# A change to a kernel

A Trainium2 kernel in Tile. Each change is traced through the code before it is run; then its result is given, and at the end why.

## The inputs

From the reference program:

~~~python
kernel_name = 'mk_gnn_preln_d4_gnn_r8_ff2d4a'
~~~

The reference program's inputs, by name, type and shape:

~~~text
x: float32 [6250, 128]
src: int32 [100000]
dst: int32 [100000]
edge_attr_32: float32 [100000, 32]
edge_attr_4: float32 [100000, 4]
edge_weight: float32 [100000]
edge_weight_n2: float32 [100000]
L0_gnn_ln_gamma: float32 [128]
L0_gnn_ln_beta: float32 [128]
L0_gnn_W_in: float32 [128, 128]
L0_gnn_b_in: float32 [128]
L0_gnn_W_u: float32 [128, 8]
L0_gnn_b_u: float32 [8]
L0_gnn_W_v: float32 [128, 8]
L0_gnn_W_ff: float32 [128, 128]
L0_gnn_b_ff: float32 [128]
L1_gnn_W: float32 [128, 128]
L1_gnn_b: float32 [128]
L1_gnn_gamma: float32 [128]
L1_gnn_beta: float32 [128]
L2_gnn_W1: float32 [128, 128]
L2_gnn_as1: float32 [128]
L2_gnn_ad1: float32 [128]
L2_gnn_b1: float32 [128]
L2_gnn_W2: float32 [128, 128]
L2_gnn_as2: float32 [128]
L2_gnn_ad2: float32 [128]
L2_gnn_b2: float32 [128]
L3_gnn_rad_W1: float32 [32, 128]
L3_gnn_rad_b1: float32 [128]
L3_gnn_rad_W2: float32 [128, 128]
L3_gnn_rad_b2: float32 [128]
L3_gnn_sph_W1: float32 [4, 128]
L3_gnn_sph_b1: float32 [128]
L3_gnn_sph_W2: float32 [128, 128]
L3_gnn_sph_b2: float32 [128]
L3_gnn_Wq: float32 [4, 32, 32]
L3_gnn_Wk: float32 [4, 32, 32]
L3_gnn_Wv: float32 [4, 32, 32]
~~~

## The kernel

This version passes the check below. Parts that the changes do not touch are left out, as marked.

~~~python
from contextlib import ExitStack
import concourse.bass as bass
import concourse.tile as tile
from concourse import mybir
from concourse._compat import with_exitstack
from concourse.masks import make_identity
F32 = mybir.dt.float32
BF16 = mybir.dt.bfloat16
F16 = mybir.dt.float16
I32 = mybir.dt.int32
U16 = mybir.dt.uint16
AF = mybir.ActivationFunctionType
# ... lines 13 to 15 left out
PSUM = bass.MemoryType.PSUM
DRAM = bass.MemoryType.DRAM
N, D, E = 6250, 128, 100000
BL, NB = 125, 50
EP, EC = 125, 800
T = 840
SP, CH = 120, 7
SC = CH * 128
SLOTS = T * 128
KL, KS = 60, 4
KE = 100
NH, HD = 8, 16
# ... lines 28 to 35 left out
def floor_(k, pool, y, shape, name):
# ... lines 37 to 43 left out
    nc.vector.tensor_scalar(up, up, 1.0, None, op0=ALU.is_ge)
    nc.vector.tensor_tensor(f, f, up, op=ALU.add)
    return f
def block_of(k, pool, ids, name):
    y = pool.tile([EP, EC], F32, name=name + "_y")
    k.nc.vector.tensor_scalar(y, ids, 0.5, 1.0 / BL, op0=ALU.add, op1=ALU.mult)
    return floor_(k, pool, y, [EP, EC], name)
def sorted_positions(k, pool, digit, bins, in_tiles, first, name):
# ... lines 52 to 54 left out
    count = pool.tile([EP, bins], F32, name=name + "_n")
    for b in range(bins):
        eq = pool.tile([EP, EC], BF16, name=name + "_eq", bufs=2)
        nc.vector.tensor_scalar(eq, d, float(b), None, op0=ALU.is_equal, op1=ALU.add,
                                accum_out=count[:, b:b + 1])
    base = pool.tile([EP, bins], F32, name=name + "_base")
    total = pool.tile([EP, bins], F32, name=name + "_tot")
    with tc.tile_pool(name=name + "_ps", bufs=1, space=PSUM) as ps:
        before = ps.tile([EP, bins], F32, name=name + "_pb")
        nc.tensor.matmul(before, lhsT=k.below[:EP, :EP], rhs=count, start=True, stop=True)
        nc.vector.tensor_copy(base, before)
        whole = ps.tile([EP, bins], F32, name=name + "_pt")
        nc.tensor.matmul(whole, lhsT=k.ones[:EP, :EP], rhs=count, start=True, stop=True)
# ... lines 68 to 73 left out
    nc.vector.tensor_tensor_scan(ends, k.ones[:EP, :bins], total, 0.0, op0=ALU.mult, op1=ALU.add)
    begins = pool.tile([EP, bins], F32, name=name + "_beg")
    nc.vector.tensor_tensor(begins, ends, total, op=ALU.subtract)
    nc.vector.tensor_scalar(begins, begins, 128.0 if in_tiles else 1.0, float(first) - 1.0,
                            op0=ALU.mult, op1=ALU.add)
    nc.vector.tensor_tensor(base, base, begins, op=ALU.add)
# ... lines 80 to 83 left out
    for b in range(bins):
        eq = pool.tile([EP, EC], BF16, name=name + "_eq", bufs=2)
        nc.vector.tensor_scalar(eq, d, float(b), None, op0=ALU.is_equal)
        run = pool.tile([EP, EC], F32, name=name + "_run", bufs=2)
        nc.vector.tensor_tensor_scan(run, eq, zero, base[:, b:b + 1], op0=ALU.add, op1=ALU.add)
# ... lines 89 to 100 left out
def scatter_pairs(k, where, pairs, table, name):
    nc, tc = k.nc, k.tc
    with tc.tile_pool(name=name, bufs=2) as p, tc.For_i(0, EC, KE) as i:
# ... lines 104 to 108 left out
def block_of_tiles(k, ends, name):
    nc, tc = k.nc, k.tc
    blk = k.keep.tile([128, T], F32, name=name + "_blk")
    row = k.keep.tile([1, T], I32, name=name + "_row")
    with tc.tile_pool(name=name, bufs=1) as p, tc.tile_pool(name=name + "_ps", bufs=1, space=PSUM) as ps:
        et = ps.tile([NB, EP], F32, name=name + "_et")
        nc.tensor.transpose(et, ends, k.ident[:EP, :EP])
# ... lines 116 to 122 stand in the diff
            nc.tensor.matmul(b, lhsT=k.ones[:NB, :], rhs=ge[:, c], start=True, stop=True)
            nc.vector.tensor_scalar(blk[:, c], b, float(NB - 1), None, op0=ALU.min)
        nc.vector.tensor_copy(row, blk[0:1, :])
    return blk, row
def to_scan(k, ps, tl, out, name):
    nc = k.nc
    for c0, c1 in ((0, 4), (4, CH)):
        p = ps.tile([SP, 4, 128], F32, name="toscan")
        for c in range(c0, c1):
            nc.tensor.transpose(p[:, c - c0, :], tl[:, c::CH], k.ident)
        nc.any.tensor_copy(out[:, c0 * 128:c1 * 128], p[:, :c1 - c0, :].rearrange("p a b -> p (a b)"))
def to_tiles(k, ps, sc, out, name):
    nc = k.nc
    view = out.rearrange("j (p c) -> j c p", c=CH)
    for c0, c1 in ((0, 4), (4, CH)):
        p = ps.tile([128, 4, SP], F32, name="totiles")
        for c in range(c0, c1):
            nc.tensor.transpose(p[:, c - c0, :], sc[:, c * 128:(c + 1) * 128], k.ident[:SP, :SP])
        nc.any.tensor_copy(view[:, c0:c1, :], p[:, :c1 - c0, :])
def sort_by_target(k, src, dst):
    nc, tc = k.nc, k.tc
    given = k.dram.tile([E, 2], F32, name="edges_given")
    table = k.dram.tile([SLOTS + 2, 2], F32, name="edges_by_target")
    with tc.tile_pool(name="st", bufs=1) as p:
# ... lines 147 to 152 left out
        with tc.tile_pool(name="st0", bufs=1) as q:
# ... lines 154 to 156 left out
            nc.scalar.dma_start(si, src.rearrange("(p c) -> p c", p=EP))
            ni = q.tile([EP, EC], I32, name="ni")
            nc.sync.dma_start(ni[0:EP - 1, :], dst[1:1 + (EP - 1) * EC].rearrange("(p c) -> p c", c=EC))
            nc.sync.dma_start(ni[EP - 1:EP, 0:EC - 1], dst[1 + (EP - 1) * EC:E].rearrange("(p c) -> p c", p=1))
            nc.sync.dma_start(ni[EP - 1:EP, EC - 1:EC], dst[E - 1:E].rearrange("(p c) -> p c", p=1))
# ... lines 162 to 167 left out
            nc.vector.tensor_tensor(fell, pairs[:, :, 0], nf, op=ALU.is_gt)
# ... lines 169 to 171 left out
            with tc.tile_pool(name="st0_ps", bufs=1, space=PSUM) as ps:
                all_falls = ps.tile([1, 1], F32, name="all_falls")
                nc.tensor.matmul(all_falls, lhsT=k.ones[:EP, 0:1], rhs=falls, start=True, stop=True)
                nc.vector.tensor_copy(unsorted, all_falls)
        some = nc.values_load(unsorted[0:1, 0:1], min_val=0, max_val=E)
        with tc.If(some > 0):
            with tc.tile_pool(name="s1", bufs=1) as q:
                b = block_of(k, q, pairs[:, :, 0], "s1b")
                place = q.tile([EP, EC], F32, name="s1place")
                nc.vector.scalar_tensor_tensor(place, b, -float(BL), pairs[:, :, 0], op0=ALU.mult, op1=ALU.add)
                where, _ = sorted_positions(k, q, place, BL, False, 0, "s1")
                scatter_pairs(k, where, pairs, given, "s1sc")
        with tc.tile_pool(name="s2", bufs=1) as q:
# ... lines 185 to 187 left out
            where, ends = sorted_positions(k, q, b, NB, True, 1, "s2")
            k.blk, k.blk_row = block_of_tiles(k, ends, "bt")
            scatter_pairs(k, where, pairs2, table, "s2sc")
    k.src_tl = k.keep.tile([128, T], I32, name="src_tl")
    k.loc_tl = k.keep.tile([128, T], F32, name="loc_tl")
    k.reset_f = k.keep.tile([SP, SC], F32, name="reset_f")
    k.reset_b = k.keep.tile([SP, SC], F32, name="reset_b")
    k.first = k.keep.tile([SP, SC], F32, name="first")
    k.row_reset = k.keep.tile([SP, 2], F32, name="row_reset")
    with tc.tile_pool(name="lay", bufs=1) as p, tc.tile_pool(name="lay_ps", bufs=2, space=PSUM) as ps:
# ... lines 198 to 200 left out
        nc.vector.tensor_tensor(k.first, prev[:, :, 0], here[:, :, 0], op=ALU.not_equal)
        nc.vector.tensor_scalar(k.reset_f, k.first, -BIG, None, op0=ALU.mult)
# ... lines 203 to 212 left out
def sort_by_source(k, src, dst, attr32, attr4, w1, w2):
    nc, tc = k.nc, k.tc
    k.pairs3 = table = k.dram.tile([SLOTS, PW], F32, name="edges_by_source")
    with tc.tile_pool(name="ss", bufs=1) as p:
# ... lines 217 to 222 left out
        with tc.tile_pool(name="ss0", bufs=1) as q:
# ... lines 224 to 238 left out
        a32 = attr32.rearrange("(p c) f -> p c f", p=EP)
        a4 = attr4.rearrange("(p c) f -> p c f", p=EP)
        with tc.tile_pool(name="s3sc", bufs=2) as q, tc.For_i(0, EC, KE) as i:
# ... lines 242 to 249 left out
def norm_transposed(k, pool, ps, b0, nb, gamma=None, beta=None):
# ... lines 251 to 305 left out
def add_to_blocks(k, ps, oh, rows, row, t0, acc, width):
    nc = k.nc
    flat = acc.rearrange("l b w -> l (b w)")
    for t in range(KS):
# ... lines 310 to 312 left out
        at = flat[:, bass.ds(b * width, width)]
        nc.vector.tensor_tensor(at, at, p, op=ALU.add)
# ... lines 315 to 325 left out
    row = pool.tile([1, KL], I32, name="row")
    nc.vector.tensor_copy(row, blk_row[:, bass.ds(i, KL)])
    return ix, loc, row
def edge_scores(k, u_table, nodes, heads, e_tl, top_tl=None):
    nc, tc = k.nc, k.tc
    width = nodes.shape[2]
    with tc.tile_pool(name="es", bufs=2) as p, tc.tile_pool(name="es_ps", bufs=2, space=PSUM) as ps:
        with tc.For_i(0, T, KL) as i:
            ix, loc, row = staged(k, p, i, k.src_tl, k.loc_tl, k.blk_row)
            for t0 in range(0, KL, KS):
# ... lines 336 to 341 left out
                to = e_tl[:, bass.ds(i + t0, KS), :]
# ... lines 343 to 352 left out
    both = pool.tile([SP, 2, heads], F32, name="ca_b")
# ... lines 354 to 358 left out
    rows = pool.tile([heads, 2, SP], F32, name="ca_r")
# ... lines 360 to 370 left out
def softmax_weights(k, e_tl, heads, top_tl=None, m_tl=None):
    nc, tc = k.nc, k.tc
    with tc.tile_pool(name="sw", bufs=1) as p, tc.tile_pool(name="sw_ps", bufs=1, space=PSUM) as ps:
# ... lines 374 to 402 left out
def messages(k, table, acc, ex_tl=None, heads=0, more=None, ones=False):
    nc, tc = k.nc, k.tc
    width = acc.shape[2]
    with tc.tile_pool(name="ms", bufs=2) as p, tc.tile_pool(name="ms_ps", bufs=2, space=PSUM) as ps:
        nc.vector.memset(acc, 0.0)
        with tc.For_i(0, T, KL) as i:
            ix, loc, row = staged(k, p, i, k.src_tl, k.loc_tl, k.blk_row)
            for t0 in range(0, KL, KS):
                rows = p.tile([128, KS, width], F32, name="ms_r", bufs=4)
                gather(k, rows[:, :, 0:D], table, ix, t0)
                at = D
# ... lines 414 to 439 left out
def layer0(k, gamma, beta, w_in, b_in, w_u, b_u, w_v, w_ff, b_ff):
# ... lines 441 to 443 left out
    with tc.tile_pool(name="l0", bufs=1) as c:
        v = c.tile([BL, NB, NH], F32, name="l0_v")
        acc = c.tile([BL, NB, D + NH + 1], F32, name="l0_acc")
# ... lines 447 to 449 left out
        with tc.tile_pool(name="l0n", bufs=2) as p, tc.tile_pool(name="l0w", bufs=1) as q, \
                tc.tile_pool(name="l0_ps", bufs=2, space=PSUM) as ps:
# ... lines 452 to 474 left out
        messages(k, xw, acc, ex, NH, ones=True)
        nc.vector.tensor_copy(k.deg, acc[:, :, D + NH])
        with tc.tile_pool(name="l0f", bufs=2) as p, tc.tile_pool(name="l0f_ps", bufs=2, space=PSUM) as ps:
# ... lines 478 to 480 left out
            for b0, nb in GROUPS:
# ... lines 482 to 486 left out
                aT = transposed(k, p, ps, a, nb)
# ... lines 488 to 491 left out
def layer1(k, w, bias, gamma, beta):
    nc, tc = k.nc, k.tc
    xw = k.dram.tile([N, D], F32, name="l1_xw")
    with tc.tile_pool(name="l1", bufs=1) as c:
        own = c.tile([BL, NB, D], F32, name="l1_own")
        acc = c.tile([BL, NB, D], F32, name="l1_acc")
# ... lines 498 to 500 left out
        with tc.tile_pool(name="l1n", bufs=2) as p, tc.tile_pool(name="l1_ps", bufs=2, space=PSUM) as ps:
# ... lines 502 to 509 left out
        with tc.tile_pool(name="l1f", bufs=2) as p, tc.tile_pool(name="l1f_ps", bufs=1, space=PSUM) as ps:
# ... lines 511 to 539 left out
def gat(k, name, w, a_s, a_d, bias, out, before=None):
# ... lines 541 to 543 left out
    with tc.tile_pool(name=name, bufs=1) as c:
        own = c.tile([BL, NB, D], F32, name=name + "_own")
        acc = c.tile([BL, NB, D + 2], F32, name=name + "_acc")
# ... lines 547 to 551 left out
        with tc.tile_pool(name=name + "n", bufs=2) as p, tc.tile_pool(name=name + "_ps", bufs=1, space=PSUM) as ps:
# ... lines 553 to 582 left out
        messages(k, table, acc, ex, 1, more=m)
        with tc.tile_pool(name=name + "f", bufs=2) as p:
# ... lines 585 to 604 left out
def layer3(k, rw1, rb1, rw2, rb2, sw1, sb1, sw2, sb2, wq, wk, wv, out):
    nc, tc = k.nc, k.tc
    kvs = k.dram.tile([N, 2 * D], F32, name="l3_kv")
    with tc.tile_pool(name="l3", bufs=1) as c:
        q = c.tile([BL, NB, D], F32, name="l3_q")
        acc = c.tile([BL, NB, D], F32, name="l3_acc")
        nc.vector.memset(acc, 0.0)
        r1 = c.tile([36, D], F32, name="l3_r1")
        nc.sync.dma_start(r1[0:32, :], rw1)
        nc.sync.dma_start(r1[32:36, :], sw1)
        r2, s2 = load_cols(k, c, rw2, "l3_r2"), load_cols(k, c, sw2, "l3_s2")
        b1, c1 = load_col(k, c, rb1, "l3_b1"), load_col(k, c, sb1, "l3_c1")
        b2, c2 = load_row(k, c, rb2, "l3_b2", 128), load_row(k, c, sb2, "l3_c2", 128)
        nc.vector.tensor_tensor(b2, b2, c2, op=ALU.add)
        with tc.tile_pool(name="l3n", bufs=2) as p, tc.tile_pool(name="l3_ps", bufs=2, space=PSUM) as ps:
            w = c.tile([D, 3, D], F32, name="l3_w")
            nc.vector.memset(w, 0.0)
            for n, a in enumerate((wq, wk, wv)):
                for h in range(H3):
                    s = slice(h * D3, (h + 1) * D3)
                    nc.sync.dma_start(w[s, n, s], a[h])
            for b0, nb in GROUPS:
                hT = norm_transposed(k, p, ps, b0, nb)
                y = blocks_matmul(k, ps, hT, w[:, 0, :], nb, D, "l3_y")
                nc.scalar.copy(q[:, b0:b0 + nb, :], y[:, :nb, :])
# ... lines 630 to 634 left out
        edges = k.pairs3.rearrange("(t j) f -> j t f", j=128)
        with tc.tile_pool(name="l3e", bufs=2) as p, tc.tile_pool(name="l3e_ps", bufs=1, space=PSUM) as ps:
            with tc.For_i(0, T, KL) as i:
# ... lines 638 to 641 left out
                for t0 in range(0, KL, KS):
                    ed = p.tile([128, KS, PW], F32, name="l3_ed", bufs=4)
                    nc.sync.dma_start(ed, edges[:, bass.ds(i + t0, KS), :])
# ... lines 645 to 647 left out
                    nc.vector.scalar_tensor_tensor(loc, blk[:, t0:t0 + KS], -float(BL), ed[:, :, 0], op0=ALU.mult, op1=ALU.add)
                    kv = p.tile([128, KS, 2 * D], F32, name="l3_kvs", bufs=4)
                    gather(k, kv, kvs, ix, 0)
                    at = ps.tile([36, KS, 128], F32, name="l3_at")
                    for t in range(KS):
                        nc.tensor.transpose(at[:, t, :], ed[:, t, 4:40], k.ident)
                    aT = p.tile([36, KS, 128], F32, name="l3_aT")
                    nc.scalar.copy(aT, at)
                    g = []
                    for rows, bias, n in ((slice(0, 32), b1, "l3_h1"), (slice(32, 36), c1, "l3_h2")):
                        h = ps.tile([D, KS, 128], F32, name=n)
                        nc.tensor.matmul(h, lhsT=r1[rows, :], rhs=aT[rows], start=True, stop=True)
                        s = p.tile([D, KS, 128], F32, name=n + "s")
                        nc.scalar.activation(s, h, AF.Silu, bias=bias)
# ... lines 662 to 680 left out
                    add_to_blocks(k, ps, oh, ms, row, t0, acc, D)
        for b0 in range(0, NB, 10):
            bs = slice(b0, b0 + 10)
            nc.vector.tensor_tensor(acc[:, bs, :], acc[:, bs, :], k.x[:, bs, :], op=ALU.add)
            nc.sync.dma_start(rows_of(out, b0, 10), acc[:, bs, :])
def constants(k):
    nc = k.nc
    k.ident = k.keep.tile([128, 128], F32, name="ident")
    make_identity(nc, k.ident)
    k.ones = k.keep.tile([128, 128], F32, name="ones")
    nc.vector.memset(k.ones, 1.0)
    k.eps = k.keep.tile([128, 1], F32, name="eps")
# ... lines 693 to 700 stand in the diff
    nc.vector.tensor_scalar(k.below, diff, 0.0, None, op0=ALU.is_gt)
    k.below_b = k.keep.tile([128, 128], BF16, name="below_b")
    nc.vector.tensor_copy(k.below_b, k.below)
    k.ones_b = k.keep.tile([128, 128], BF16, name="ones_b")
    nc.vector.tensor_copy(k.ones_b, k.ones)
NR = 49
NP = NR * 128
DUMMY = NP
JC = 48
# ... lines 710 to 715 left out
COL = [sum(CAPS[:b]) for b in range(NR + 1)]
TC = COL[NR]
TB = 18
TT = NR * TB
NGROUPS = [(b, min(4, NR - b)) for b in range(0, NR, 4)]
def survey(k, dst):
    nc, tc = k.nc, k.tc
    k.node_i = k.keep.tile([128, NR], I32, name="node_i")
    k.start_i = k.keep.tile([128, NR], I32, name="start_i")
    k.degree = k.keep.tile([128, NR], F32, name="degree")
    k.odd = k.keep.tile([1, 1], I32, name="odd")
    with tc.tile_pool(name="sv", bufs=1) as p:
        odd = p.tile([1, 2], F32, name="sv_odd")
        deg = p.tile([128, NR], F32, name="sv_deg")
        with tc.tile_pool(name="sv0", bufs=1) as q, tc.tile_pool(name="sv0_ps", bufs=1, space=PSUM) as ps:
# ... lines 731 to 734 left out
            nc.scalar.dma_start(ni[EP - 1:EP, 0:EC - 1], dst[1 + (EP - 1) * EC:E].rearrange("(p c) -> p c", p=1))
            nc.scalar.dma_start(ni[EP - 1:EP, EC - 1:EC], dst[E - 1:E].rearrange("(p c) -> p c", p=1))
# ... lines 737 to 744 left out
            KC = 16
            with tc.tile_pool(name="sv1", bufs=3) as r:
                for c0 in range(0, EC, KC):
                    a = r.tile([EP, KC, 128], BF16, name="sv_a")
                    nc.vector.tensor_tensor(a, k.iota_l[:EP, None, :].to_broadcast([EP, KC, 128]),
                                            lo[:, c0:c0 + KC, None].to_broadcast([EP, KC, 128]), op=ALU.is_equal)
                    b = r.tile([EP, KC, NR], BF16, name="sv_b")
                    nc.vector.tensor_tensor(b, k.iota_l[:EP, None, :NR].to_broadcast([EP, KC, NR]),
                                            hi[:, c0:c0 + KC, None].to_broadcast([EP, KC, NR]), op=ALU.is_equal)
                    for c in range(KC):
                        nc.tensor.matmul(hist, lhsT=a[:, c, :], rhs=b[:, c, :], start=(c0 + c == 0), stop=(c0 + c == EC - 1))
            fell = q.tile([EP, EC], F32, name="sv_fell")
            falls = q.tile([EP, 1], F32, name="sv_falls")
            nc.vector.tensor_tensor(fell, di, ni, op=ALU.is_gt)
            nc.vector.tensor_reduce(falls, fell, axis=AX.X, op=ALU.add)
            fall_ps = ps.tile([1, 1], F32, name="sv_fall_ps")
            nc.tensor.matmul(fall_ps, lhsT=k.ones[:EP, 0:1], rhs=falls, start=True, stop=True)
# ... lines 762 to 764 left out
        nc.gpsimd.iota(val[:, 0, :], pattern=[[128, NR]], base=0, channel_multiplier=1, allow_small_or_imprecise_dtypes=True)
        one_nr = k.ones[:, :NR]
# ... lines 767 to 769 left out
        with tc.tile_pool(name="sv2_ps", bufs=1, space=PSUM) as ps:
            st = ps.tile([128, NR], F32, name="sv_st")
            nc.tensor.matmul(st, lhsT=k.below, rhs=deg, start=True, stop=False)
            nc.tensor.matmul(st, lhsT=k.ones, rhs=upto, start=False, stop=True)
# ... lines 774 to 777 left out
        nc.vector.tensor_scalar(real, val[:, 0, :], float(N), None, op0=ALU.is_lt)
        nc.vector.scalar_tensor_tensor(key, deg, 1.0, real, op0=ALU.add, op1=ALU.mult)
        nc.vector.tensor_scalar(key, key, float(KEYS - 1), None, op0=ALU.min)
# ... lines 781 to 789 left out
        sums = p.tile([128, KEYS], F32, name="sv_sums")
# ... lines 791 to 795 left out
        with tc.tile_pool(name="sv3_ps", bufs=1, space=PSUM) as ps:
# ... lines 797 to 818 left out
        with tc.tile_pool(name="sv4", bufs=1) as q, tc.tile_pool(name="sv4_ps", bufs=1, space=PSUM) as ps:
# ... lines 820 to 838 left out
        over = p.tile([1, NR], F32, name="sv_over")
        nc.vector.tensor_tensor(over, k.degree[0:1, :], caps, op=ALU.is_gt)
        nc.vector.tensor_reduce(odd[:, 1:2], over, axis=AX.X, op=ALU.add)
        both = p.tile([1, 1], F32, name="sv_both")
        nc.vector.tensor_tensor(both, odd[:, 0:1], odd[:, 1:2], op=ALU.add)
        nc.vector.tensor_copy(k.odd, both)
def places(k, src):
# ... lines 846 to 848 left out
    with tc.tile_pool(name="pl", bufs=1) as p:
# ... lines 850 to 857 left out
        it = p.tile([128, JC], F32, name="pl_it")
        nc.gpsimd.iota(it, pattern=[[1, JC]], base=0, channel_multiplier=0, allow_small_or_imprecise_dtypes=True)
# ... lines 860 to 887 left out
def fetch(k, p, table, b, width, name, more=0):
# ... lines 889 to 894 left out
def normed(k, p, x, out):
# ... lines 896 to 901 left out
    nc.scalar.activation(r[:, 0:1], mv[:, 1:2], AF.Sqrt, bias=k.eps)
    nc.vector.reciprocal(r[:, 0:1], r[:, 0:1])
    nc.vector.scalar_tensor_tensor(r[:, 1:2], mv[:, 0:1], -1.0, r[:, 0:1], op0=ALU.mult, op1=ALU.mult)
    nc.scalar.activation(out, x, AF.Relu, bias=r[:, 1:2], scale=r[:, 0:1])
def times(k, p, ps, h, w, width):
    nc = k.nc
    ty = ps.tile([128, 512], F32, name="tm_ty")
    nc.tensor.transpose(ty[:, 0:128], h, k.ident)
    hT = p.tile([128, 128], F32, name="tm_hT")
    nc.scalar.copy(hT, ty[:, 0:128])
# ... lines 912 to 914 left out
def with_scores(k, c, ps, w, scores, name):
# ... lines 916 to 920 left out
    at = 0
    for s in scores:
        nc.sync.dma_start(a[:, at:at + s.shape[1]], s)
        at += s.shape[1]
    ty = ps.tile([128, 512], F32, name="tm_ty")
    nc.tensor.transpose(ty[:, 0:128], full[:, 0:D], k.ident)
# ... lines 927 to 932 left out
def fast0_nodes(k, c, x, gamma, beta, w_in, b_in, w_u, b_u, w_v, table, xv):
    nc, tc = k.nc, k.tc
    W = D + 2 * NH
    with tc.tile_pool(name="f0", bufs=2) as p, tc.tile_pool(name="f0_ps", bufs=2, space=PSUM) as ps:
        w, a = with_scores(k, c, ps, w_in, (w_u, w_v), "f0_w")
        g, bt = load_row(k, c, gamma, "f0_g", 128), load_row(k, c, beta, "f0_bt", 128)
        bias = c.tile([128, W], F32, name="f0_bias")
        nc.sync.dma_start(bias[:, 0:D], b_in.rearrange("(o f) -> o f", o=1).to_broadcast([128, D]))
        nc.vector.memset(bias[:, D:W], 0.0)
        nc.sync.dma_start(bias[:, D:D + NH], b_u.rearrange("(o f) -> o f", o=1).to_broadcast([128, NH]))
# ... lines 943 to 945 left out
        nc.vector.tensor_tensor(bias[:, D:W], bias[:, D:W], y[:, 0:2 * NH], op=ALU.add)
# ... lines 947 to 953 left out
        def norm(out, v, nb):
# ... lines 955 to 961 left out
            nc.scalar.activation(st[:, :nb, 3], st[:, :nb, 2], AF.Sqrt, bias=k.eps, scale=1.0 / D)
# ... lines 963 to 965 left out
        for b0, nb in NGROUPS:
# ... lines 967 to 973 left out
            ys = p.tile([128, 4, D + NH], F32, name="f0_ys")
            for b in range(nb):
                y = times(k, p, ps, h[:, b, :], w, W)
                nc.vector.tensor_tensor(ys[:, b, :], y[:, 0:D + NH], bias[:, 0:D + NH], op=ALU.add)
                nc.vector.tensor_tensor(nat[:, b0 + b, D:D + NH], y[:, D + NH:W], bias[:, D + NH:W], op=ALU.add)
# ... lines 979 to 994 stand in the diff
    nc.vector.tensor_tensor(b2, b2, c2, op=ALU.add)
    scale = c.tile([EP, EC], F32, name="ew_scale")
    lane = c.tile([EP, EC], F32, name="ew_lane")
    with tc.tile_pool(name="ew0", bufs=1) as q:
        w = q.tile([EP, EC], F32, name="ew_w")
        nc.sync.dma_start(scale, ew1.rearrange("(p c) -> p c", p=EP))
        nc.sync.dma_start(w, ew2.rearrange("(p c) -> p c", p=EP))
        nc.vector.scalar_tensor_tensor(scale, scale, float(D3) ** -0.5, w, op0=ALU.mult, op1=ALU.mult)
        i = q.tile([EP, EC], I32, name="ew_i")
        nc.scalar.dma_start(i, src.rearrange("(p c) -> p c", p=EP))
        j = q.tile([EP, EC], I32, name="ew_j")
# ... lines 1006 to 1031 stand in the diff
                y = ay[:EP, 256 + n * D:256 + (n + 1) * D]
# ... lines 1033 to 1043 stand in the diff
    b = q.tile([128, TC], I32, name="sp_b")
    nc.vector.tensor_scalar(b, k.ell, 7, None, op0=ALU.logical_shift_right)
    d = q.tile([128, TC], BF16, name="sp_d")
    nc.vector.tensor_copy(d, b)
    count = q.tile([128, NR], F32, name="sp_count")
    yield
    for n in range(NR):
        eq = q.tile([128, TC], BF16, name="sp_eq", bufs=2)
        nc.vector.tensor_scalar(eq, d, float(n), None, op0=ALU.is_equal, op1=ALU.add, accum_out=count[:, n:n + 1])
        yield
# ... lines 1054 to 1066 stand in the diff
    zero = q.tile([128, TC], BF16, name="sp_z")
    nc.vector.memset(zero, 0.0)
    pos = q.tile([128, TC], F32, name="sp_pos")
    nc.vector.memset(pos, -1.0)
    yield
    for n in range(NR):
        eq = q.tile([128, TC], BF16, name="sp_eq", bufs=2)
        nc.vector.tensor_scalar(eq, d, float(n), None, op0=ALU.is_equal)
        run = q.tile([128, TC], F32, name="sp_run", bufs=2)
        nc.vector.tensor_tensor_scan(run, eq, zero, base[:, n:n + 1], op0=ALU.add, op1=ALU.add)
        nc.vector.copy_predicated(pos, eq.bitcast(U16), run)
        yield
    w, x = q.tile([128, TC], I32, name="sp_w"), q.tile([128, TC], I32, name="sp_x")
    nc.vector.tensor_copy(w, pos)
    nc.vector.tensor_scalar(x, w, 7, None, op0=ALU.logical_shift_right)
    nc.vector.tensor_copy(k.tile3, x)
# ... lines 1083 to 1098 stand in the diff
        nc.vector.tensor_scalar(t, it, k.tile3[:, cc:cc + 1], None, op0=ALU.is_equal)
        l = c.tile([128, 2, 128], F16, name="sr_l", bufs=2)
        lane = k.lane3[:, cc:cc + 1]
        nc.vector.tensor_scalar(l[:, 0, :], it[:, 0:128], lane, float(cc + 1), op0=ALU.is_equal, op1=ALU.mult)
        nc.vector.tensor_scalar(l[:, 1, :], it[:, 0:128], lane, own, op0=ALU.is_equal, op1=ALU.mult)
        for n in range(2):
            for h in range(2):
                nc.tensor.matmul(acc[:, n, h, 0:HT], lhsT=l[:, n, :], rhs=t[:, h * HT:(h + 1) * HT],
                                 start=(cc == 0), stop=(cc == TC - 1))
        yield
    for h in range(2):
        lo = c.tile([128, HT], F32, name="sr_lo")
        nc.scalar.copy(lo, acc[:, 1, h, 0:HT])
        nc.vector.scalar_tensor_tensor(k.ids[:, h * HT:(h + 1) * HT], acc[:, 0, h, 0:HT], 128.0, lo, op0=ALU.mult, op1=ALU.add)
    yield
def take(steps, n):
    for _ in range(n):
        if next(steps, 0) == 0:
            return
def fast_layers(k, x, src, edges, l0, l1, l2a, l2b, l3, after):
    nc, tc = k.nc, k.tc
    gamma, beta, w_in, b_in, w_u, b_u, w_v, w_ff, b_ff = l0
    with ExitStack() as ctx:
        c = k.fast = ctx.enter_context(tc.tile_pool(name="fast", bufs=1))
# ... lines 1123 to 1127 left out
        with tc.tile_pool(name="f0c", bufs=1) as q:
            fast0_nodes(k, q, x, gamma, beta, w_in, b_in, w_u, b_u, w_v, t0, xv)
        places(k, src)
# ... lines 1131 to 1135 left out
        b1, g1, e1 = (load_row(k, c, a, n, 128) for a, n in zip(l1[1:], ("b1", "g1", "e1")))
        b2, b3 = load_row(k, c, l2a[3], "b2", 128), load_row(k, c, l2b[3], "b3", 128)
        with tc.tile_pool(name="fw_ps", bufs=1, space=PSUM) as ps:
# ... lines 1139 to 1142 left out
        for n, a in enumerate(l3[8:11]):
            for h in range(H3):
                s = slice(h * D3, (h + 1) * D3)
                nc.sync.dma_start(w4[s, n, s], a[h])
        k.pairs = k.dram.tile([(TC + 1) * 128, 2 * D + 1], F32, name="pair_rows")
        none = c.tile([128, 2 * D + 1], F32, name="pair_none")
        nc.gpsimd.memset(none, 0.0)
        nc.gpsimd.memset(none[:, D:D + 1], -1.0)
        nc.scalar.dma_start(k.pairs[0:128, :], none)
        dinv = c.tile([128, NR], F32, name="dinv")
# ... lines 1153 to 1164 stand in the diff
                    in_offset=bass.IndirectOffsetOnAxis(ap=k.node_i[:, b:b + 1], axis=0))
                n = CAPS[b]
                rows = fetch(k, p, t0, b, D + NH, "g0_x")
                e = p.tile([128, WM, NH], F32, name="g0_e")[:, :n, :]
                nc.vector.tensor_tensor(e, rows[:, :n, D:D + NH], xp[:, b, None, D:D + NH].to_broadcast([128, n, NH]), op=ALU.add)
# ... lines 1170 to 1186 left out
                h = p.tile([128, D], F32, name="g0_h")
                normed(k, p, xb, h)
                y = times(k, p, ps, h, w1, D)
                nc.vector.tensor_scalar(own[:, b, 0:D], y, dinv[:, b:b + 1], None, op0=ALU.mult)
                by_node(k, t1, own[:, b, 0:D], b, "t1")
# ... lines 1192 to 1200 stand in the diff
                return min(128, N - b * 128)
            with tc.tile_pool(name="g1_st", bufs=1, space=PSUM) as ps1:
                mean = ps1.tile([128, D], F32, name="g1_mean")
                for b in range(NR):
                    n = CAPS[b]
                    rows = fetch(k, p, t1, b, D, "g1_x")
                    a = acc[:, b, :]
                    nc.vector.tensor_reduce(a, rows[:, :n, :].rearrange("p w d -> p d w"), axis=AX.X, op=ALU.add)
                    nc.vector.tensor_tensor(a, a, own[:, b, 0:D], op=ALU.add)
                    nc.vector.scalar_tensor_tensor(a, a, dinv[:, b:b + 1], b1, op0=ALU.mult, op1=ALU.add)
                    nc.tensor.matmul(mean, lhsT=k.ones[:real(b), :], rhs=acc[:real(b), b, :], start=(b == 0), stop=(b == NR - 1))
                    take(weights, 3)
                    take(ids, 6)
# ... lines 1214 to 1216 left out
            with tc.tile_pool(name="g1_st2", bufs=1, space=PSUM) as ps1:
                var = ps1.tile([128, D], F32, name="g1_var")
                for b0, nb in NGROUPS:
                    a = acc[:, b0:b0 + nb, :]
# ... lines 1221 to 1223 left out
                    for b in range(b0, b0 + nb):
                        nc.tensor.matmul(var, lhsT=k.ones[:real(b), :], rhs=sq[:real(b), b - b0, :], start=(b == 0), stop=(b == NR - 1))
                nc.scalar.activation(r, var, AF.Sqrt, bias=k.eps, scale=1.0 / N)
            nc.vector.reciprocal(r, r)
            nc.vector.tensor_tensor(r, r, g1, op=ALU.mult)
            with tc.tile_pool(name="g1_ps", bufs=2, space=PSUM) as ps:
                for b0, nb in NGROUPS:
                    a = acc[:, b0:b0 + nb, :]
# ... lines 1232 to 1241 left out
        for name, table, bias in (("g2", t2, b2), ("g3", t3, b3)):
            with tc.tile_pool(name=name, bufs=2) as p, tc.tile_pool(name=name + "_ps", bufs=2, space=PSUM) as ps:
                for b in range(NR):
                    n = CAPS[b] + 1
                    rows = fetch(k, p, table, b, D + 1, name + "_x", more=1)
                    nc.scalar.copy(rows[:, n - 1, :], own[:, b, 0:D + 1])
# ... lines 1248 to 1252 left out
                    nc.scalar.activation(e, e, AF.Exp, bias=s[:, 0:1])
# ... lines 1254 to 1259 left out
                    nc.vector.scalar_tensor_tensor(a, a, s[:, 2:3], bias, op0=ALU.mult, op1=ALU.add)
                    if name == "g2":
# ... lines 1262 to 1264 left out
                        nc.vector.tensor_copy(own[:, b, :], y)
                        by_node(k, t3, own[:, b, 0:D + 1], b, "t3")
                        take(weights, 3)
                    else:
                        pair_rows(k, p, ps, xp[:, b, 0:D], a, w4, b, after)
# ... lines 1270 to 1275 stand in the diff
    n = CAPS[b]
    qx = p.tile([128, 2 * D], F32, name="pr_qx")
    nc.vector.tensor_tensor(qx[:, D:2 * D], x, a, op=ALU.add)
    h = p.tile([128, D], F32, name="pr_h")
    normed(k, p, qx[:, D:2 * D], h)
    y = times(k, p, ps, h, w, 3 * D)
    nc.scalar.copy(qx[:, 0:D], y[:, 0:D])
    by_node(k, after, qx, b, "after")
    kv = p.tile([128, 2, D], F32, name="pr_kv")
    nc.scalar.copy(kv, y[:, D:3 * D].rearrange("p (a d) -> p a d", a=2))
    for c0 in range(0, n, WE):
        m = min(WE, n - c0)
        at = k.start_i[:, b:b + 1]
        if c0:
            at = p.tile([128, 1], I32, name="pr_at")
            nc.vector.tensor_scalar(at, k.start_i[:, b:b + 1], c0, None, op0=ALU.add)
        e = p.tile([128, WE, D + 1], F32, name="pr_e")
        nc.gpsimd.indirect_dma_start(
            out=e[:, 0:m, :].rearrange("p w d -> p (w d)"), out_offset=None, in_=k.edges,
            in_offset=bass.IndirectOffsetOnAxis(ap=at, axis=0))
        nc.vector.tensor_tensor(e[:, 0:m, 0:D], e[:, 0:m, 0:D], kv[:, 0:1, :].to_broadcast([128, m, D]), op=ALU.mult)
        first = (COL[b] + c0 + 1) * 128
        to = k.pairs[first:first + m * 128, :].rearrange("(w p) f -> p w f", p=128)
        nc.sync.dma_start(to[:, :, 0:D + 1], e[:, 0:m, :])
        nc.scalar.dma_start(to[:, :, D + 1:2 * D + 1], kv[:, 1:2, :].to_broadcast([128, m, D]))
def fast_pairs(k, after, out):
    nc, tc = k.nc, k.tc
    with tc.tile_pool(name="fp", bufs=2) as p, tc.tile_pool(name="fp_ps", bufs=2, space=PSUM) as ps:
        for h in range(NR):
            qx = p.tile([128, 2 * D], F32, name="fp_qx")
            nc.sync.dma_start(qx, after[h * 128:(h + 1) * 128, :])
            rows = p.tile([128, TB, 2 * D + 1], F32, name="fp_rows", bufs=3)
            for t in range(TB):
                nc.gpsimd.indirect_dma_start(
                    out=rows[:, t, :], out_offset=None, in_=k.pairs,
                    in_offset=bass.IndirectOffsetOnAxis(ap=k.ids[:, h * TB + t:h * TB + t + 1], axis=0))
            oh = p.tile([128, TB, 128], F32, name="fp_oh")
            nc.vector.tensor_tensor(oh, k.iota_l[:, None, :].to_broadcast([128, TB, 128]),
                                    rows[:, :, D:D + 1].to_broadcast([128, TB, 128]), op=ALU.is_equal)
            al = p.tile([128, TB, H3], F32, name="fp_al")
            for t0 in range(0, TB, 4):
                nt = min(4, TB - t0)
                ts = slice(t0, t0 + nt)
                tr = ps.tile([128, 4, 128], F32, name="fp_tr")
                for t in range(nt):
                    nc.tensor.transpose(tr[:, t, :], oh[:, t0 + t, :], k.ident)
                ot = p.tile([128, 4, 128], F32, name="fp_ot")
                nc.scalar.copy(ot[:, :nt, :], tr[:, :nt, :])
# ... lines 1324 to 1331 left out
            acc = ps.tile([128, D], F32, name="fp_acc")
            for t in range(TB):
                nc.tensor.matmul(acc, lhsT=oh[:, t, :], rhs=rows[:, t, D + 1:2 * D + 1], start=(t == 0), stop=(t == TB - 1))
            y = p.tile([128, D], F32, name="fp_y")
            nc.vector.tensor_tensor(y, qx[:, D:2 * D], acc, op=ALU.add)
# ... lines 1337 to 1339 left out
def tile_gnn(ctx: ExitStack, tc: tile.TileContext, x, src, dst, attr32, attr4, ew1, ew2, l0, l1, l2a, l2b, l3, out):
# ... lines 1341 to 1343 left out
    k.keep = ctx.enter_context(tc.tile_pool(name="keep", bufs=1))
    k.dram = ctx.enter_context(tc.tile_pool(name="dram", bufs=1, space=DRAM))
    constants(k)
    survey(k, dst)
    after = k.dram.tile([NP, 2 * D], F32, name="after")
    k.ids = k.keep.tile([128, TT], I32, name="ids")
    k.odd3 = k.keep.tile([1, 1], I32, name="odd3")
    odd = nc.values_load(k.odd[0:1, 0:1], min_val=0, max_val=E + NR)
    with tc.If(odd > 0) as cmp:
        keep = k.keep
        with tc.tile_pool(name="any", bufs=1) as k.keep:
# ... lines 1355 to 1360 left out
            with tc.tile_pool(name="l2", bufs=1) as p:
# ... lines 1362 to 1365 left out
        k.keep = keep
# ... lines 1367 to 1370 left out
    with tc.If(odd3 > 0) as cmp:
        keep = k.keep
        with tc.tile_pool(name="late", bufs=1) as k.keep:
# ... lines 1374 to 1377 left out
        k.keep = keep
    with cmp.Else():
        fast_pairs(k, after, out)
_EDGES = ['x', 'src', 'dst', 'edge_attr_32', 'edge_attr_4', 'edge_weight', 'edge_weight_n2']
# ... lines 1382 to 1390 left out
def kernel(**inputs):
# ... lines 1392 to 1402 left out
    edges = [given(n) for n in _EDGES]
# ... lines 1404 to 1413 left out
~~~

## The check

Each version is built for the chip and then run in the instruction-level simulator with its race detector on. The run must end, and the outputs must be finite and agree with the reference within bounds. A version can fail by a data race, a semaphore race, a deadlock, NaN or inf, wrong values, a read of memory that it has not written, or a refusal by the build. The simulator fills memory that was never written with NaN and refuses most reads of bytes that still belong to an earlier tile. Tile gives a tile its slot at its first write; tiles of one tag take their slots in the order in which the code first writes them, while other ready work may be reordered; a deadlock over slots is found when the kernel is built.

## Change 1, to the kernel above

~~~diff
--- before.py
+++ after.py
@@ -116,7 +116,7 @@
         e = p.tile([NB, 1], F32, name=name + "_e")
         nc.vector.tensor_copy(e, et[:, 0:1])
         ge = p.tile([NB, T], F32, name=name + "_ge")
-        nc.vector.tensor_scalar(ge, k.iota_t[:NB, :], e, None, op0=ALU.is_ge)
+        nc.vector.tensor_scalar(ge, k.iota_t[:NB, :T], e, None, op0=ALU.is_ge)
         for h in range(2):
             c = slice(h * (T // 2), (h + 1) * (T // 2))
             b = ps.tile([128, T // 2], F32, name=name + "_b")
@@ -693,8 +693,8 @@
     nc.vector.memset(k.eps, EPS)
     k.iota_l = k.keep.tile([128, 128], F32, name="iota_l")
     nc.gpsimd.iota(k.iota_l, pattern=[[1, 128]], base=0, channel_multiplier=0, allow_small_or_imprecise_dtypes=True)
-    k.iota_t = k.keep.tile([128, T], F32, name="iota_t")
-    nc.gpsimd.iota(k.iota_t, pattern=[[1, T]], base=0, channel_multiplier=0, allow_small_or_imprecise_dtypes=True)
+    k.iota_t = k.keep.tile([128, TT], F32, name="iota_t")
+    nc.gpsimd.iota(k.iota_t, pattern=[[1, TT]], base=0, channel_multiplier=0, allow_small_or_imprecise_dtypes=True)
     diff = k.keep.tile([128, 128], F32, name="diff")
     nc.gpsimd.iota(diff, pattern=[[1, 128]], base=0, channel_multiplier=-1, allow_small_or_imprecise_dtypes=True)
     k.below = k.keep.tile([128, 128], F32, name="below")
@@ -979,16 +979,24 @@
             rows = slice(b0 * 128, (b0 + nb) * 128)
             nc.sync.dma_start(table[rows, :].rearrange("(b l) f -> l b f", l=128), ys[:, :nb, :])
             nc.sync.dma_start(xv[rows, :].rearrange("(b l) f -> l b f", l=128), nat[:, b0:b0 + nb, :])
+def by_engines(start, out, in_):
+    for rows in (slice(0, 112), slice(112, EP)):
+        start(out[rows], in_[rows])
 def edge_weights(k, c, ps, src, attr32, attr4, ew1, ew2, rw1, rb1, rw2, rb2, sw1, sb1, sw2, sb2):
     nc, tc = k.nc, k.tc
-    KC = 10
+    KC, KO = 20, 10
     k.edges = k.dram.tile([E + RUN, D + 1], F32, name="edge_rows")
     z = c.tile([RUN, D + 1], F32, name="ew_z")
     nc.gpsimd.memset(z, 0.0)
     nc.scalar.dma_start(k.edges[E:E + RUN, :], z)
-    r1 = c.tile([36, D], F32, name="ew_r1")
-    nc.sync.dma_start(r1[0:32, :], rw1)
-    nc.sync.dma_start(r1[32:36, :], sw1)
+    r1 = c.tile([128, 4, D], F32, name="ew_r1")
+    s1 = c.tile([4 * KO, KO, D], F32, name="ew_s1")
+    nc.gpsimd.memset(r1, 0.0)
+    nc.gpsimd.memset(s1, 0.0)
+    for v in range(4):
+        nc.sync.dma_start(r1[32 * v:32 * (v + 1), v, :], rw1)
+    for v in range(KO):
+        nc.sync.dma_start(s1[4 * v:4 * (v + 1), v, :], sw1)
     r2, s2 = load_cols(k, c, rw2, "ew_r2"), load_cols(k, c, sw2, "ew_s2")
     b1, c1 = load_col(k, c, rb1, "ew_b1"), load_col(k, c, sb1, "ew_c1")
     b2, c2 = load_row(k, c, rb2, "ew_b2", 1), load_row(k, c, sb2, "ew_c2", 1)
@@ -1006,26 +1014,35 @@
         nc.vector.tensor_scalar(j, i, 127, None, op0=ALU.bitwise_and)
         nc.vector.tensor_copy(lane, j)
     yield
-    a32 = attr32.rearrange("(p c) f -> p c f", p=EP)
-    a4 = attr4.rearrange("(p c) f -> p c f", p=EP)
-    to = k.edges[0:E, :].rearrange("(p c) f -> p c f", p=EP)
+    a32 = attr32.rearrange("(p c) f -> p (c f)", p=EP)
+    a4 = attr4.rearrange("(p c) f -> p (c f)", p=EP)
+    to = k.edges[0:E, :].rearrange("(p c) f -> p (c f)", p=EP)
     for c0 in range(0, EC, KC):
-        cs = slice(c0, c0 + KC)
-        a = c.tile([EP, KC, 36], F32, name="ew_a", bufs=2)
-        nc.sync.dma_start(a[:, :, 0:32], a32[:, cs, :])
-        nc.sync.dma_start(a[:, :, 32:36], a4[:, cs, :])
-        out = c.tile([EP, KC, D + 1], F32, name="ew_out", bufs=2)
-        nc.vector.tensor_copy(out[:, :, D], lane[:, cs])
+        a = c.tile([EP, KC * 32], F32, name="ew_a", bufs=2)
+        by_engines(nc.sync.dma_start, a, a32[:, c0 * 32:(c0 + KC) * 32])
+        d = c.tile([EP, KC * 4], F32, name="ew_d", bufs=2)
+        by_engines(nc.sync.dma_start, d, a4[:, c0 * 4:(c0 + KC) * 4])
+        aT = dT = out = None
         for t in range(0, KC, 2):
             ay = ps.tile([128, 512], F32, name="ew_ay")
-            for n in range(2):
-                nc.tensor.transpose(ay[:36, n * EP:(n + 1) * EP], a[:, t + n, :], k.ident[:EP, :EP])
-            aT = c.tile([36, 2 * EP], F32, name="ew_aT", bufs=2)
-            nc.scalar.copy(aT, ay[:36, 0:2 * EP])
+            if t % KO == 0:
+                nc.tensor.transpose(ay[:KO * 4, 0:EP], d[:, t * 4:(t + KO) * 4], k.ident[:EP, :EP])
+                dT = c.tile([KO * 4, EP], F32, name="ew_dT", bufs=2)
+                nc.scalar.copy(dT, ay[:KO * 4, 0:EP])
+            if t % 4 == 0:
+                nc.tensor.transpose(ay[:, EP:2 * EP], a[:, t * 32:(t + 4) * 32], k.ident[:EP, :EP])
+                aT = c.tile([128, EP], F32, name="ew_aT", bufs=2)
+                nc.scalar.copy(aT, ay[:, EP:2 * EP])
+            if t % KO == 0:
+                out = c.tile([EP, KO, D + 1], F32, name="ew_out", bufs=2)
+                nc.vector.tensor_copy(out[:, :, D], lane[:, c0 + t:c0 + t + KO])
             h = ps.tile([D, 2, 2 * EP], F32, name="ew_h")
             g = c.tile([D, 2, 2 * EP], F32, name="ew_g", bufs=2)
-            for n, (rows, bias) in enumerate(((slice(0, 32), b1), (slice(32, 36), c1))):
-                nc.tensor.matmul(h[:, n, :], lhsT=r1[rows, :], rhs=aT[rows], start=True, stop=True)
+            for n in range(2):
+                e = slice(n * EP, (n + 1) * EP)
+                nc.tensor.matmul(h[:, 0, e], lhsT=r1[:, (t + n) % 4, :], rhs=aT, start=True, stop=True)
+                nc.tensor.matmul(h[:, 1, e], lhsT=s1[:, (t + n) % KO, :], rhs=dT, start=True, stop=True)
+            for n, bias in enumerate((b1, c1)):
                 nc.scalar.activation(g[:, n, :], h[:, n, :], AF.Silu, bias=bias)
             for n in range(2):
                 e = slice(n * EP, (n + 1) * EP)
@@ -1033,11 +1050,12 @@
                 nc.tensor.matmul(y, lhsT=g[:, 0, e], rhs=r2, start=True, stop=False)
                 nc.tensor.matmul(y, lhsT=g[:, 1, e], rhs=s2, start=False, stop=False)
                 nc.tensor.matmul(y, lhsT=k.ones[0:1, :EP], rhs=b2, start=False, stop=True)
-                nc.scalar.activation(out[:, t + n, 0:D], y, AF.Identity, scale=scale[:, c0 + t + n:c0 + t + n + 1])
-            if t + 2 == KC:
-                nc.sync.dma_start(to[:, cs, :], out)
+                nc.scalar.activation(out[:, t % KO + n, 0:D], y, AF.Identity, scale=scale[:, c0 + t + n:c0 + t + n + 1])
+            if (t + 2) % KO == 0:
+                at = (c0 + t + 2 - KO) * (D + 1)
+                by_engines(nc.sync.dma_start, to[:, at:at + KO * (D + 1)], out.rearrange("p c f -> p (c f)"))
             yield
-def source_places(k, c, q):
+def source_places(k, c, q, acc):
     nc, tc = k.nc, k.tc
     k.tile3 = c.tile([128, TC], F32, name="sp_tile")
     k.lane3 = c.tile([128, TC], F32, name="sp_lane")
@@ -1054,13 +1072,12 @@
     base = q.tile([128, NR], F32, name="sp_base")
     first = q.tile([128, NR], F32, name="sp_first")
     nc.gpsimd.iota(first, pattern=[[TB * 128, NR]], base=-1, channel_multiplier=0, allow_small_or_imprecise_dtypes=True)
-    with tc.tile_pool(name="sp_ps", bufs=1, space=PSUM) as ps:
-        y = ps.tile([128, 2, NR], F32, name="sp_y")
-        nc.tensor.matmul(y[:, 0, :], lhsT=k.below, rhs=count, start=True, stop=True)
-        nc.vector.tensor_tensor(base, y[:, 0, :], first, op=ALU.add)
-        nc.tensor.matmul(y[:, 1, :], lhsT=k.ones, rhs=count, start=True, stop=True)
-        over = q.tile([1, NR], F32, name="sp_over")
-        nc.vector.tensor_scalar(over, y[0:1, 1, :], float(TB * 128), None, op0=ALU.is_gt)
+    y = acc[:, 0, :, 0:NR]
+    nc.tensor.matmul(y[:, 0, :], lhsT=k.below, rhs=count, start=True, stop=True)
+    nc.vector.tensor_tensor(base, y[:, 0, :], first, op=ALU.add)
+    nc.tensor.matmul(y[:, 1, :], lhsT=k.ones, rhs=count, start=True, stop=True)
+    over = q.tile([1, NR], F32, name="sp_over")
+    nc.vector.tensor_scalar(over, y[0:1, 1, :], float(TB * 128), None, op0=ALU.is_gt)
     odd = q.tile([1, 1], F32, name="sp_odd")
     nc.vector.tensor_reduce(odd, over, axis=AX.X, op=ALU.add)
     nc.vector.tensor_copy(k.odd3, odd)
@@ -1083,16 +1100,13 @@
     nc.vector.tensor_scalar(x, w, 127, None, op0=ALU.bitwise_and)
     nc.vector.tensor_copy(k.lane3, x)
     yield
-def source_rows(k, c, ps):
+def source_rows(k, c, acc):
     nc = k.nc
     HT = TT // 2
     it = c.tile([128, TT], F16, name="sr_it")
-    f = c.tile([128, TT], F32, name="sr_f")
-    nc.gpsimd.iota(f, pattern=[[1, TT]], base=0, channel_multiplier=0, allow_small_or_imprecise_dtypes=True)
-    nc.scalar.copy(it, f)
+    nc.scalar.copy(it, k.iota_t)
     own = c.tile([128, 1], F32, name="sr_own")
     nc.gpsimd.iota(own, pattern=[[0, 1]], base=0, channel_multiplier=1, allow_small_or_imprecise_dtypes=True)
-    acc = ps.tile([128, 2, 2, 512], F32, name="sr_acc")
     yield
     for cc in range(TC):
         t = c.tile([128, TT], F16, name="sr_t", bufs=2)
@@ -1153,12 +1167,14 @@
         nc.scalar.activation(dinv, k.degree, AF.Sqrt, bias=k.ones[:, 0:1])
         nc.vector.reciprocal(dinv, dinv)
         later = ctx.enter_context(tc.tile_pool(name="later", bufs=1))
-        weights = edge_weights(k, later, ctx.enter_context(tc.tile_pool(name="later_ps", bufs=1, space=PSUM)),
-                               src, *edges, *l3[0:8])
+        places3 = ctx.enter_context(tc.tile_pool(name="sr_ps", bufs=1, space=PSUM)).tile([128, 2, 2, 512], F32, name="sr_acc")
+        mlp = ctx.enter_context(ExitStack())
+        weights = edge_weights(k, mlp.enter_context(tc.tile_pool(name="mlp", bufs=1)),
+                               mlp.enter_context(tc.tile_pool(name="mlp_ps", bufs=1, space=PSUM)), src, *edges, *l3[0:8])
         take(weights, 1)
         with tc.tile_pool(name="g0s", bufs=1) as ps0, \
                 tc.tile_pool(name="g0", bufs=2) as p, tc.tile_pool(name="g0_ps", bufs=2, space=PSUM) as ps:
-            spots = source_places(k, later, ps0)
+            spots = source_places(k, later, ps0, places3)
             for b in range(NR):
                 nc.gpsimd.indirect_dma_start(
                     out=xp[:, b, :], out_offset=None, in_=xv,
@@ -1192,9 +1208,7 @@
                 take(spots, 3)
                 take(weights, 3)
             take(spots, 3 * NR)
-        rows_ps = ctx.enter_context(tc.tile_pool(name="sr_ps", bufs=1, space=PSUM))
-        ids = source_rows(k, later, rows_ps)
-        take(ids, 1)
+        ids = source_rows(k, later, places3)
         with tc.tile_pool(name="g1", bufs=2) as p:
             acc = p.tile([128, NR, D], F32, name="acc", bufs=1)
             def real(b):
@@ -1270,6 +1284,8 @@
                     take(ids, 6)
                 if name == "g2":
                     take(weights, EC)
+            if name == "g2":
+                mlp.close()
         take(ids, TC)
 def pair_rows(k, p, ps, x, a, w, b, after):
     nc = k.nc
~~~

### Trace

1. Hunks in order.
- `block_of_tiles`: reads `k.iota_t[:NB, :T]`.
- `constants`: `iota_t` widens from T=840 to TT=882 columns.
- `by_engines` splits a DMA into rows 0:112 and 112:125. `edge_weights`: KC=20, KO=10; `r1` [128,4,D] and `s1` [40,10,D] are zeroed, then filled in diagonal blocks.
- Edge loop: flat views, tags `ew_a`, `ew_d`, `ew_dT`, `ew_aT`, `ew_out`; new transposes into `ew_ay`; four matmuls into `ew_h`.
- Output index `t % KO + n`; a store every KO edges; `source_places` gains `acc`.
- `sp_ps` is removed; `y` becomes a view of `acc`.
- `source_rows`: `it` is copied from `k.iota_t`; `acc` is passed in.
- `fast_layers`: `sr_ps` opens before `g0`; pools `mlp`, `mlp_ps` sit on their own ExitStack.
- `take(ids, 1)` is removed.
- `mlp.close()` runs after `g2`.

2. `iota_t`. `ge` [50,840] matches `[:NB, :T]`. `it` [128,882] F16 matches the wider tile, which `constants` writes at the start; integers up to 881 are exact in fp16. Any other reader of `iota_t` would lie in the left-out lines.

3. Weights. `r1[32v:32v+32, v, :]` holds `rw1`, the rest is zero from the memset, which Tile orders before the DMAs. `s1[4v:4v+4, v, :]` holds `sw1`; its odd start partitions belong to DMA destinations only. The matmul reads `s1[:, j, :]` over partitions 0:40, the same start as `dT`. Every byte read is written.

4. Transposes, by hand. `a` has 640 columns, `d` 80. `aT` is rebuilt at t=0,4,8,12,16; t=16 reads `a[:, 512:640]`, the last columns. Row 32·j+f of `aT` is feature f of edge t+j. At t=6, `aT` dates from t=4, and `(t+n)%4` = 2,3 selects edges 6,7. `dT` is rebuilt at t=0 (`d[:, 0:40]`) and t=10 (`d[:, 40:80]`); t=18 gives `(t+n)%KO` = 8,9, edges 18,19. At t=10 no `a` transpose is issued and `aT` from t=8 supplies blocks 2,3, edges 10,11. The selection is right on each trip, and the off-block terms are zero times finite data.

5. `ew_ay` columns. The `d` transpose writes 0:125, the `a` transpose 125:250, and `y = ay[:EP, 256 + n * D:256 + (n + 1) * D]` covers 256:512. All operands are fp32, so the 500-byte offset is element-aligned, and the earlier code wrote at the same offset. Each copy reads exactly what its transpose wrote. Does a transpose fall inside an open `y` group? The three matmuls of a group are adjacent in one trip, and the next trip takes a fresh `ew_ay` tile of the same single slot, which waits for the release. Trips such as t=2 first write the tile through `y`. No group is broken.

6. `ew_h` is [128,2,250] fp32, 2000 bytes, one bank. The four matmuls each carry `start=True, stop=True` on disjoint columns: 0:125, 250:375, 125:250, 375:500. The Trainium skill, PSUM — Partial Sum Buffer, states that a first matmul clears only the written-bits of its bank, not the data, so the earlier results remain readable by the two activations. Its warning on row tiles: lhsT of 128 and of 40 partitions both start at partition 0, so both use the first rows of the array rather than separate row tiles. All 500 columns are written before `g[:, n, :]` reads them.

7. `ew_out`. At t=0: lane column for edges c0..c0+9, rows `t % KO + n` run 0..9 over t=0..8, and at t=8 `at = c0*129`. At t=18 `at = (c0+10)*129`; for c0=780 this ends at 800·129, the row length. Each tile has all ten rows and the lane column written before its store. Rows 0:112 and 112:125 cover EP. Each tag has two slots and one tile live at a time in program order, which rules out a slot cycle.

8. Step count of `weights`. There are 40·10 = 400 trips, against 80·5 = 400 before. `take(weights, EC)` exhausts the generator inside `g2`, so no `mlp` tile is touched after `mlp.close()`. `k.edges` is a DRAM tile of `k.dram` and outlives the close; `pair_rows` reads it in `g3`.

9. Pool order. Opened: `later`, `sr_ps`, `mlp`, `mlp_ps`. The `if name == "g2":` that holds `mlp.close()` is indented level with `with tc.tile_pool(name=name, ...)`, so the `g2` pools are already closed. `mlp_ps` then `mlp` close as the last opened still live. `k.tile3` and `k.lane3` remain in `later`, where `source_rows` reads them.

10. PSUM banks. `sr_acc` is 2·2·512·4 = 8192 bytes, 4 banks; `mlp_ps` holds `ew_ay` and `ew_h`, 2 banks. In `g0`, `times` uses `tm_ty` with bufs=2, 2 banks: total 8. Would a second tag in `g0_ps` overflow? Lines 912 to 914 and 1170 to 1186 are left out. The passing code ran `g2` with 4 + 2 banks and `times` in a bufs=2 pool, which bounds `times` at 2 banks; the printed `g0` lines show no other PSUM tile. `g1` and `g2` keep their former totals; `g3` drops to 6.

11. `y = acc[:, 0, :, 0:NR]`. `y[:, 0, :]` lies in the first bank of the tile, `y[:, 1, :]` in the second, 49 columns each, both written with `start=True` before `base` and `over` read them. In `source_rows`, cc=0 writes all four banks with `start=(cc == 0)`, overwriting columns 0:441. The tile is shared, so Tile orders these matmuls after the two VectorE reads, which the removed pool's release used to cover. The final reads stay within 0:HT.

12. `take(ids, 1)` removed. The setup now runs in the first `take(ids, 6)`, within `g1`, allocating from `later` as the per-step tiles already did; the iota for `own` moves with it. `ids` needs TC + 2 steps; the closing `take(ids, TC)` follows 49·6 steps in `g1` alone, so the last stage that writes `k.ids` is reached. `spots` needs about 2·49 plus a few steps and is drained before `source_rows` starts.

13. SBUF per partition. New: `ew_a` 5120, `ew_d` 640, `ew_aT` and `ew_dT` about 2000, `r1` 2048, `s1` 5120, `iota_t` +168. Gone: 2880, 2000, 512 and `sr_f` 3528. Net growth is about 6 KiB until `g2` ends, with `mlp` freed in `g3`. The total cannot be formed from the printed lines.

14. Weighing. No fault follows from the traced lines. The riskiest new access is the reuse of `sr_acc` by `source_places`, closed by `start=(cc == 0)` and Tile's dependency on the shared tile. The open risks are refusals by the build: PSUM at exactly 8 banks in `g0` and the SBUF growth. The forecast is a pass.

Verdict before the run: it passes the check (chance of passing: 66 in 100).

### Result

The version passed the check. It also gave the right result on a Trainium2 chip.

## Why change 1 passed

A near version failed with a data race:

~~~text
PsumBankConflict: PSUM bank conflict (core 0): PE WRITE(ew_h_15485) and the earlier PE WRITE(ew_h_15485) both use PSUM bank 5, partitions 0-31, and nothing orders them: the earlier instruction is PE instruction #1782 and engine PE is only synchronized with PE instructions through #1780. PSUM collision: two Tensor Engine matmuls from different row tiles (stationary operands at SBUF partitions 0 and 32, tiling mode 32x128) write the same PSUM bank quadrant (partitions 0-127 and 0-127) without ordering. The PE array runs different row tiles of one tiling mode concurrently; on trn2 this is NRT error 1004 (PSUM_COLLISION) at 4 or more fp32 columns per matmul and silently wrong sums at 1-2 columns [cut]
~~~

From that version to this one (the hunks that bear on the fault; one other is left out):

~~~diff
--- before.py
+++ after.py
@@ -990,12 +990,12 @@
     nc.gpsimd.memset(z, 0.0)
     nc.scalar.dma_start(k.edges[E:E + RUN, :], z)
-    r1 = c.tile([128, D], F32, name="ew_r1")
-    s1 = c.tile([96, 8, D], F32, name="ew_s1")
+    r1 = c.tile([128, 4, D], F32, name="ew_r1")
+    s1 = c.tile([4 * KO, KO, D], F32, name="ew_s1")
+    nc.gpsimd.memset(r1, 0.0)
     nc.gpsimd.memset(s1, 0.0)
-    for g in range(4):
-        nc.sync.dma_start(r1[32 * g:32 * (g + 1), :], rw1)
-    for g in range(3):
-        for v in range(8):
-            nc.sync.dma_start(s1[32 * g + 4 * v:32 * g + 4 * (v + 1), v, :], sw1)
+    for v in range(4):
+        nc.sync.dma_start(r1[32 * v:32 * (v + 1), v, :], rw1)
+    for v in range(KO):
+        nc.sync.dma_start(s1[4 * v:4 * (v + 1), v, :], sw1)
     r2, s2 = load_cols(k, c, rw2, "ew_r2"), load_cols(k, c, sw2, "ew_s2")
     b1, c1 = load_col(k, c, rb1, "ew_b1"), load_col(k, c, sb1, "ew_c1")
@@ -1041,8 +1041,6 @@
             for n in range(2):
                 e = slice(n * EP, (n + 1) * EP)
-                at = (t + n) % 4 * 32
-                nc.tensor.matmul(h[:, 0, e], lhsT=r1[at:at + 32, :], rhs=aT[at:at + 32, :], start=True, stop=True)
-                at, v = (t + n) // 8 * 32, (t + n) % 8
-                nc.tensor.matmul(h[:, 1, e], lhsT=s1[at:min(at + 32, KC * 4), v, :], rhs=dT[at:min(at + 32, KC * 4), :], start=True, stop=True)
+                nc.tensor.matmul(h[:, 0, e], lhsT=r1[:, (t + n) % 4, :], rhs=aT, start=True, stop=True)
+                nc.tensor.matmul(h[:, 1, e], lhsT=s1[:, (t + n) % KO, :], rhs=dT, start=True, stop=True)
             for n, bias in enumerate((b1, c1)):
                 nc.scalar.activation(g[:, n, :], h[:, n, :], AF.Silu, bias=bias)
~~~

The weakest place is `ew_h`, [128, 2, 250] fp32, 2000 bytes, one PSUM bank that takes four matmuls in a row with no other engine between them. The Trainium skill, PSUM — Partial Sum Buffer, states the deciding rule, and the message repeats it: two TensorE writes from different row tiles of one tiling mode into one bank and quadrant collide.

The near version picked an edge by slicing partitions, `lhsT=r1[at:at + 32, :]` with `at = (t + n) % 4 * 32`. At t=0 the operands start at partitions 0, 0, 32, 0, which matches "stationary operands at SBUF partitions 0 and 32, tiling mode 32x128". The pair is likely the n=1 `r1` matmul and a start-0 matmul next to it. That version on a chip: not run.

This version picks the edge along the free dimension: `lhsT=r1[:, (t + n) % 4, :]` and `lhsT=s1[:, (t + n) % KO, :]` always start at partition 0. The zeroed block-diagonal `r1` and `s1` cancel the other edges' rows, which is why `nc.gpsimd.memset(r1, 0.0)` is needed.

The kernel before the change also wrote `ew_h` from starts 0 and 32, but a Silu activation reading that bank stood between the two matmuls and likely ordered them.

The trace in hindsight. Step 6 decided it: both stationary operands start at partition 0, so `ew_h` sees no second row tile. Steps 3 and 4 supplied the zero blocks and the edge selection. Step 14 named the reuse of `sr_acc` as the riskiest access, while the near version broke at `ew_h`.

Step 2 (other readers of `iota_t`), step 10 (PSUM tags in `g0` and the body of `times`) and step 13 (the SBUF total) rested on left-out lines. The build's acceptance settles both open doubts: PSUM fits in `g0`, and the net SBUF growth of 6176 bytes per partition fits.

To carry over. When a change puts several matmuls back to back into one PSUM bank and quadrant, list the start partition of each stationary operand; different 32-row starts in one tiling mode need an ordering between them or separate banks or quadrants.
